# Rebalancing the per-step schedule of a four-layer channel-mixing kernel: part of the channel scaling moves to GpSimd, the tensor engine's products and transposes are reordered, and the sync queue's loads and moves are regated

A Trainium2 kernel in raw Bass, reviewed for correctness before it was run.

## The reference

~~~python
import numpy as np
import jax
import jax.numpy as jnp
def _softmax(x, axis=-1):
    return jax.nn.softmax(x, axis=axis)
def _gelu(x):
    return jax.nn.gelu(x, approximate=True)
def _silu(x):
    return jax.nn.silu(x)
def _sigmoid(x):
    return jax.nn.sigmoid(x)
def _layernorm(x, axis=-1, eps=1e-5):
    m = jnp.mean(x, axis=axis, keepdims=True)
    v = jnp.var(x, axis=axis, keepdims=True)
    return (x - m) / jnp.sqrt(v + eps)
def _scatter_add(tgt, idx, src, axis=0):
    return tgt.at[idx].add(src)
def _segment_sum(src, seg, n):
    return jax.ops.segment_sum(src, seg, n)
kernel_name = 'mk_conv_seq_d4_conv_nchw16_583793'
def setup_inputs(seed: int = 0):
    np.random.seed(seed)
    _w = jnp.asarray
    def _rec_inputs():
        import jax
        import jax.numpy as jnp
        _gk = jax.random.key(seed)
        x = -7.109e-05 + 0.9999 * jax.random.normal(jax.random.fold_in(_gk, 1), (1, 16, 2048, 2048), jnp.float32)
        return x
    x = _rec_inputs()
    def _L0_conv_setup():
        import jax, jax.numpy as jnp
        import numpy as np
        B, N, T, S = (1, 16, 2048, 2048)
        G, I = (1, 2)
        M = N // G
        key = jax.random.key(seed)
        ks = jax.random.split(key, 8)
        return {'inputs': jax.random.normal(ks[0], (B, N, T, S), dtype=jnp.float32), 'qw1': jax.random.normal(ks[1], (B, T, G, I, M), dtype=jnp.float32) * 0.05, 'qw2': jax.random.normal(ks[2], (B, T, G, I, M), dtype=jnp.float32) * 0.05, 'kw1': jax.random.normal(ks[3], (B, S, G, I, M), dtype=jnp.float32) * 0.05, 'kw2': jax.random.normal(ks[4], (B, S, G, I, M), dtype=jnp.float32) * 0.05, 'qdd': jax.random.normal(ks[5], (B, T, G, M), dtype=jnp.float32) * 0.05, 'kdd': jax.random.normal(ks[6], (B, S, G, M), dtype=jnp.float32) * 0.05, 'w': jax.random.normal(ks[7], (G, M, M), dtype=jnp.float32) * 0.02}
    _L0_conv_all = _L0_conv_setup()
    _L0_conv_in = {k: v for k, v in _L0_conv_all.items() if k in ('qw1', 'qw2', 'kw1', 'kw2', 'qdd', 'kdd', 'w', )}
    del _L0_conv_all
    def _L1_conv_setup():
        import jax, jax.numpy as jnp
        import numpy as np
        B, N, T, S = (1, 16, 2048, 2048)
        G, I = (1, 2)
        M = N // G
        key = jax.random.key(seed)
        ks = jax.random.split(key, 8)
        return {'inputs': jax.random.normal(ks[0], (B, N, T, S), dtype=jnp.float32), 'qw1': jax.random.normal(ks[1], (B, T, G, I, M), dtype=jnp.float32) * 0.05, 'qw2': jax.random.normal(ks[2], (B, T, G, I, M), dtype=jnp.float32) * 0.05, 'kw1': jax.random.normal(ks[3], (B, S, G, I, M), dtype=jnp.float32) * 0.05, 'kw2': jax.random.normal(ks[4], (B, S, G, I, M), dtype=jnp.float32) * 0.05, 'qdd': jax.random.normal(ks[5], (B, T, G, M), dtype=jnp.float32) * 0.05, 'kdd': jax.random.normal(ks[6], (B, S, G, M), dtype=jnp.float32) * 0.05, 'w': jax.random.normal(ks[7], (G, M, M), dtype=jnp.float32) * 0.02}
    _L1_conv_all = _L1_conv_setup()
    _L1_conv_in = {k: v for k, v in _L1_conv_all.items() if k in ('qw1', 'qw2', 'kw1', 'kw2', 'qdd', 'kdd', 'w', )}
    del _L1_conv_all
    def _L2_conv_setup():
        import jax, jax.numpy as jnp
        import numpy as np
        B, H, T, S = (1, 16, 2048, 2048)
        G, I = (1, 2)
        M = H // G
        key = jax.random.key(seed)
        ks = jax.random.split(key, 8)
        scale = 0.02
        return {'inputs': jax.random.normal(ks[0], (B, H, T, S), dtype=jnp.float32), 'w': jax.random.normal(ks[1], (G, M, M), dtype=jnp.float32) * scale, 'qw1': jax.random.normal(ks[2], (B, T, G, I, M), dtype=jnp.float32) * scale, 'qw2': jax.random.normal(ks[3], (B, T, G, I, M), dtype=jnp.float32) * scale, 'kw1': jax.random.normal(ks[4], (B, S, G, I, M), dtype=jnp.float32) * scale, 'kw2': jax.random.normal(ks[5], (B, S, G, I, M), dtype=jnp.float32) * scale, 'qdd': jax.random.normal(ks[6], (B, T, G, M), dtype=jnp.float32) * scale, 'kdd': jax.random.normal(ks[7], (B, S, G, M), dtype=jnp.float32) * scale}
    _L2_conv_all = _L2_conv_setup()
    _L2_conv_in = {k: v for k, v in _L2_conv_all.items() if k in ('w', 'qw1', 'qw2', 'kw1', 'kw2', 'qdd', 'kdd', )}
    del _L2_conv_all
    def _L3_conv_setup():
        import jax, jax.numpy as jnp
        import numpy as np
        B, N, T, S = (1, 16, 2048, 2048)
        G, I = (1, 2)
        M = N // G
        key = jax.random.key(seed)
        ks = jax.random.split(key, 8)
        return {'inputs': jax.random.normal(ks[0], (B, N, T, S), dtype=jnp.float32), 'qw1': jax.random.normal(ks[1], (B, T, G, I, M), dtype=jnp.float32) * 0.05, 'qw2': jax.random.normal(ks[2], (B, T, G, I, M), dtype=jnp.float32) * 0.05, 'kw1': jax.random.normal(ks[3], (B, S, G, I, M), dtype=jnp.float32) * 0.05, 'kw2': jax.random.normal(ks[4], (B, S, G, I, M), dtype=jnp.float32) * 0.05, 'qdd': jax.random.normal(ks[5], (B, T, G, M), dtype=jnp.float32) * 0.05, 'kdd': jax.random.normal(ks[6], (B, S, G, M), dtype=jnp.float32) * 0.05, 'w': jax.random.normal(ks[7], (G, M, M), dtype=jnp.float32) * 0.02}
    _L3_conv_all = _L3_conv_setup()
    _L3_conv_in = {k: v for k, v in _L3_conv_all.items() if k in ('qw1', 'qw2', 'kw1', 'kw2', 'qdd', 'kdd', 'w', )}
    del _L3_conv_all
    return {
        "x": x,
        "L0_conv_qw1": _L0_conv_in["qw1"],
        "L0_conv_qw2": _L0_conv_in["qw2"],
        "L0_conv_kw1": _L0_conv_in["kw1"],
        "L0_conv_kw2": _L0_conv_in["kw2"],
        "L0_conv_qdd": _L0_conv_in["qdd"],
        "L0_conv_kdd": _L0_conv_in["kdd"],
        "L0_conv_w": _L0_conv_in["w"],
        "L1_conv_qw1": _L1_conv_in["qw1"],
        "L1_conv_qw2": _L1_conv_in["qw2"],
        "L1_conv_kw1": _L1_conv_in["kw1"],
        "L1_conv_kw2": _L1_conv_in["kw2"],
        "L1_conv_qdd": _L1_conv_in["qdd"],
        "L1_conv_kdd": _L1_conv_in["kdd"],
        "L1_conv_w": _L1_conv_in["w"],
        "L2_conv_w": _L2_conv_in["w"],
        "L2_conv_qw1": _L2_conv_in["qw1"],
        "L2_conv_qw2": _L2_conv_in["qw2"],
        "L2_conv_kw1": _L2_conv_in["kw1"],
        "L2_conv_kw2": _L2_conv_in["kw2"],
        "L2_conv_qdd": _L2_conv_in["qdd"],
        "L2_conv_kdd": _L2_conv_in["kdd"],
        "L3_conv_qw1": _L3_conv_in["qw1"],
        "L3_conv_qw2": _L3_conv_in["qw2"],
        "L3_conv_kw1": _L3_conv_in["kw1"],
        "L3_conv_kw2": _L3_conv_in["kw2"],
        "L3_conv_qdd": _L3_conv_in["qdd"],
        "L3_conv_kdd": _L3_conv_in["kdd"],
        "L3_conv_w": _L3_conv_in["w"],
    }
def reference(x, L0_conv_qw1, L0_conv_qw2, L0_conv_kw1, L0_conv_kw2, L0_conv_qdd, L0_conv_kdd, L0_conv_w, L1_conv_qw1, L1_conv_qw2, L1_conv_kw1, L1_conv_kw2, L1_conv_qdd, L1_conv_kdd, L1_conv_w, L2_conv_w, L2_conv_qw1, L2_conv_qw2, L2_conv_kw1, L2_conv_kw2, L2_conv_qdd, L2_conv_kdd, L3_conv_qw1, L3_conv_qw2, L3_conv_kw1, L3_conv_kw2, L3_conv_qdd, L3_conv_kdd, L3_conv_w):
    import jax
    import jax.numpy as jnp
    def _L0_conv_ref(inputs, qw1, qw2, kw1, kw2, qdd, kdd, w):
        import jax, jax.numpy as jnp
        import numpy as np
        B, N, T, S = (1, 16, 2048, 2048)
        G, I = (1, 2)
        M = N // G
        b, n, t, s = inputs.shape
        g, m = (w.shape[0], w.shape[1])
        x = inputs.reshape(b, g, m, t, s)
        wi = w + jnp.eye(m, dtype=w.dtype)
        ret = jnp.einsum('BGMTS,GMN->BGNTS', x, wi)
        hq = jnp.einsum('BGMTS,BTGIM->BGITS', x, qw1)
        ret = ret + jnp.einsum('BGITS,BTGIM->BGMTS', hq, qw2)
        hk = jnp.einsum('BGMTS,BSGIM->BGITS', x, kw1)
        ret = ret + jnp.einsum('BGITS,BSGIM->BGMTS', hk, kw2)
        ret = ret + jnp.einsum('BGMTS,BTGM->BGMTS', x, qdd)
        ret = ret + jnp.einsum('BGMTS,BSGM->BGMTS', x, kdd)
        return ret.reshape(b, n, t, s)
    def _L1_conv_ref(inputs, qw1, qw2, kw1, kw2, qdd, kdd, w):
        import jax, jax.numpy as jnp
        import numpy as np
        B, N, T, S = (1, 16, 2048, 2048)
        G, I = (1, 2)
        M = N // G
        b, n, t, s = inputs.shape
        g, m = (w.shape[0], w.shape[1])
        x = inputs.reshape(b, g, m, t, s)
        wi = w + jnp.eye(m, dtype=w.dtype)
        ret = jnp.einsum('BGMTS,GMN->BGNTS', x, wi)
        hq = jnp.einsum('BGMTS,BTGIM->BGITS', x, qw1)
        ret = ret + jnp.einsum('BGITS,BTGIM->BGMTS', hq, qw2)
        hk = jnp.einsum('BGMTS,BSGIM->BGITS', x, kw1)
        ret = ret + jnp.einsum('BGITS,BSGIM->BGMTS', hk, kw2)
        ret = ret + jnp.einsum('BGMTS,BTGM->BGMTS', x, qdd)
        ret = ret + jnp.einsum('BGMTS,BSGM->BGMTS', x, kdd)
        return ret.reshape(b, n, t, s)
    def _L2_conv_ref(inputs, w, qw1, qw2, kw1, kw2, qdd, kdd):
        import jax, jax.numpy as jnp
        import numpy as np
        B, H, T, S = (1, 16, 2048, 2048)
        G, I = (1, 2)
        M = H // G
        b, h, t, s = inputs.shape
        x = inputs.reshape(b, G, h // G, t, s)
        wI = w + jnp.eye(w.shape[-1], dtype=w.dtype)
        ret = jnp.einsum('BGMTS,GMN->BGNTS', x, wI)
        hq = jnp.einsum('BGMTS,BTGIM->BGITS', x, qw1)
        ret = ret + jnp.einsum('BGITS,BTGIM->BGMTS', hq, qw2)
        hk = jnp.einsum('BGMTS,BSGIM->BGITS', x, kw1)
        ret = ret + jnp.einsum('BGITS,BSGIM->BGMTS', hk, kw2)
        ret = ret + x * qdd.transpose(0, 2, 3, 1)[:, :, :, :, None]
        ret = ret + x * kdd.transpose(0, 2, 3, 1)[:, :, :, None, :]
        return ret.reshape(b, h, t, s)
    def _L3_conv_ref(inputs, qw1, qw2, kw1, kw2, qdd, kdd, w):
        import jax, jax.numpy as jnp
        import numpy as np
        B, N, T, S = (1, 16, 2048, 2048)
        G, I = (1, 2)
        M = N // G
        b, n, t, s = inputs.shape
        g, m = (w.shape[0], w.shape[1])
        x = inputs.reshape(b, g, m, t, s)
        wi = w + jnp.eye(m, dtype=w.dtype)
        ret = jnp.einsum('BGMTS,GMN->BGNTS', x, wi)
        hq = jnp.einsum('BGMTS,BTGIM->BGITS', x, qw1)
        ret = ret + jnp.einsum('BGITS,BTGIM->BGMTS', hq, qw2)
        hk = jnp.einsum('BGMTS,BSGIM->BGITS', x, kw1)
        ret = ret + jnp.einsum('BGITS,BSGIM->BGMTS', hk, kw2)
        ret = ret + jnp.einsum('BGMTS,BTGM->BGMTS', x, qdd)
        ret = ret + jnp.einsum('BGMTS,BSGM->BGMTS', x, kdd)
        return ret.reshape(b, n, t, s)
    def _gn(v, G=8, eps=1e-5):
        B_, C_, H_, W_ = v.shape
        g = v.reshape(B_, G, C_ // G, H_, W_)
        m = jnp.mean(g, axis=(2, 3, 4), keepdims=True)
        s = jnp.var(g, axis=(2, 3, 4), keepdims=True)
        return ((g - m) / jnp.sqrt(s + eps)).reshape(v.shape)
    def _ln_c(v, eps=1e-6):
        m = jnp.mean(v, axis=1, keepdims=True)
        s = jnp.var(v, axis=1, keepdims=True)
        return (v - m) / jnp.sqrt(s + eps)
    def _ln_t(v, eps=1e-5):
        m = jnp.mean(v, axis=-1, keepdims=True)
        s = jnp.var(v, axis=-1, keepdims=True)
        return (v - m) / jnp.sqrt(s + eps)
    def _to_tokens(v):
        B_, C_, H_, W_ = v.shape
        return v.reshape(B_, C_, H_ * W_).transpose(0, 2, 1)
    def _from_tokens(t, like):
        B_, C_, H_, W_ = like.shape
        return t.transpose(0, 2, 1).reshape(B_, C_, H_, W_)
    x = _L0_conv_ref(x, L0_conv_qw1, L0_conv_qw2, L0_conv_kw1, L0_conv_kw2, L0_conv_qdd, L0_conv_kdd, L0_conv_w)
    x = _L1_conv_ref(x, L1_conv_qw1, L1_conv_qw2, L1_conv_kw1, L1_conv_kw2, L1_conv_qdd, L1_conv_kdd, L1_conv_w)
    x = _L2_conv_ref(x, L2_conv_w, L2_conv_qw1, L2_conv_qw2, L2_conv_kw1, L2_conv_kw2, L2_conv_qdd, L2_conv_kdd)
    x = _L3_conv_ref(x, L3_conv_qw1, L3_conv_qw2, L3_conv_kw1, L3_conv_kw2, L3_conv_qdd, L3_conv_kdd, L3_conv_w)
    return x
_drawn_inputs = setup_inputs
def setup_inputs(seed=0):
    import zlib
    import numpy as np
    out = dict(_drawn_inputs(seed))
    spreads = {}
    factors = {'L0_conv_qw1': 4.154,
     'L0_conv_qw2': 4.139,
     'L0_conv_kw1': 4.121,
     'L0_conv_kw2': 4.127,
     'L1_conv_qw1': 4.221,
     'L1_conv_qw2': 4.202,
     'L1_conv_kw1': 4.192,
     'L1_conv_kw2': 4.196,
     'L2_conv_qw1': 8.0,
     'L2_conv_qw2': 8.0,
     'L2_conv_kw1': 8.0,
     'L2_conv_kw2': 8.0,
     'L2_conv_qdd': 2.857,
     'L2_conv_kdd': 2.848,
     'L3_conv_qw1': 4.156,
     'L3_conv_qw2': 4.133,
     'L3_conv_kw1': 4.131,
     'L3_conv_kw2': 4.134}
    for name, (base, spread) in spreads.items():
        noise = np.random.default_rng([zlib.crc32(name.encode()), seed]).standard_normal(out[name].shape)
        drawn = base * np.exp(spread * noise) if base else spread * noise
        out[name] = jnp.asarray(drawn.astype(out[name].dtype))
    for name, factor in factors.items():
        out[name] = (out[name] * factor).astype(out[name].dtype)
    return out
~~~

## The kernel before

This version failed with a data race:

~~~text
RaceCondition: Single-core race (core 0)
WRITE(pixelsa) without proper synchronization with prior op READ(pixelsa) which is PE instruction #223, but this WRITE is only synchronized with PE instructions through #222. The current op is SDMA packets on HWDGE queue of SP (qSPDynamicHW) engines 0,1,2,3,4,5,6,7 (#67 on engine 0).
Prior Instruction I-1689 :  PE Matmult wait:S[by_t_copied]>=R[PE_tmp_1686] out=[dt.float32@tr_psum1_set:[[512, 128], [1, 128]]] in=[dt.float32@consts_set:[[176, 128], [1, 128]], dt.float32@pixelsa_set+12:[[4096, 128], [32, 128]]] start_tensor_calc=True stop_tensor_calc=True is_transpose=True tile_size=(128, 128) tile_position=(0, 0) 
Current Instruction I-232 :  SP DMACopy wait:S[bx_staged]>=R[SP_tmp_229] out=[dt.float32@pixelsa_set:[[4096, 8], [256, 16], [1, 256]]] in=[dt.float32@stage_set:[[2048, 128], [1, 1], [1, 256]]] queue=qSPDynamicHW mode=Copy oob_is_err=True cce_op=AluOpType.bypass single_packet=False ant_dge_precooked=False  update:S[bx_moved0]+=16
~~~

~~~python
from contextlib import ExitStack
import concourse.bass as bass
from concourse import mybir
F32 = mybir.dt.float32
ALU = mybir.AluOpType
ACT = mybir.ActivationFunctionType
P = 128
C = 16
L = 4
RANK = 2
T = S = 2048
G8 = P // C
TC = 256
SC = P
TG = TC // G8
SG = SC // G8
CHUNKS = T // TC
PAIRS = S // SC // 2
FREE = C * TC
BANK = 512
UNITS = FREE // BANK
AG = BANK // P
BG = BANK // TC
MIX_BANKS = 4
BX_BANKS = 2
TR_BANKS = 2
TR_LAG = 3
STAGE = 4
DMA = 16
HALF = 16
A_UNITS = L * TG // HALF
RAW = HALF * C * RANK
COEF = HALF * (RANK + 1)
KS = 2 * RANK * C + C
POOL_C = 12
HK_OPS = RANK * C
K2_OPS = RANK * C - POOL_C - 1
EARLY, FM0, FM2, EVERY, SC0, SC2, SCB, SCB2, BM0, BM2, BFIRST, AHEAD = 1, 6, 10, 3, 6, 3, 2, 2, 8, 5, 0, 2
V_SLOTS = 4
B_STEPS, A_STEPS = 4, 5
class Step:
    def __init__(self, it, k, ch, pr, first=False, last=False, chunk_end=False):
        self.it, self.k, self.ch, self.pr = it, k, ch, pr
        self.first, self.last, self.chunk_end = first, last, chunk_end
        self.has_m, self.has_e = not (last and k == 4), not first
        self.m_slot, self.e_slot = k % 2, (k + 1) % 2
        self.m_layer = 0 if k in (0, 1, 4) else 2
        self.e_layer = 1 if k in (1, 2) else 3
        self.parity = k % 2
        self.tr_extra = UNITS * {0: 0, 1: 1, 2: 2, 3: 4, 4: 6}[k]
        self.tr_new = UNITS if self.m_layer == 2 else 0
    def count(self, per_step, extra=0):
        return self.it * (4 * per_step) + (per_step * self.k + extra)
    def transposed(self, extra=0):
        return self.it * (6 * UNITS) + (self.tr_extra + extra)
    def pairs(self, per_pair, extra=0):
        return self.it * per_pair + extra
def build_program(nc, x_t, x_s, q_second, q_coef, k_second, k_coef, k_scalars, w, shapes, out):
    with ExitStack() as ctx:
        def sb(name, cols):
            return ctx.enter_context(nc.sbuf_tensor(name, [P, cols], F32))
        def sem(name):
            return ctx.enter_context(nc.semaphore(name))
        by_t = [sb(f"by_t{x}", FREE) for x in "ab"]
        by_s = [sb(f"by_s{x}", FREE) for x in "ab"]
        pixels = [sb(f"pixels{x}", FREE) for x in "ab"]
        stage = sb("stage", STAGE * BANK)
        a_table = [sb(f"a_table{l}", TG * P) for l in range(L)]
        b_table = [sb(f"b_table{j}", SG * P) for j in range(2)]
        b_second = [sb(f"b_second{j}", RAW) for j in range(2)]
        b_coef = [sb(f"b_coef{j}", COEF) for j in range(2)]
        a_second = [sb(f"a_second{j}", RAW) for j in range(2)]
        a_coef = [sb(f"a_coef{j}", COEF) for j in range(2)]
        rank_terms = sb("rank_terms", RAW)
        diag_terms = sb("diag_terms", HALF * C)
        compact = sb("compact", HALF * C)
        hk = sb("hk", 2 * RANK * TC)
        v = sb("v", V_SLOTS * TC)
        kscal = [sb(f"kscal{j}", KS) for j in range(2)]
        w_eye = sb("w_eye", L * C)
        consts = sb("consts", P + 2 * G8 + 2 * C)
        ident = consts[:, 0:P]
        same_t = consts[:, P:P + G8]
        same_s = consts[:, P + G8:P + 2 * G8]
        eye_t = consts[:, P + 2 * G8:P + 2 * G8 + C]
        eye_s = consts[:, P + 2 * G8 + C:]
        mix_psum = [ctx.enter_context(nc.psum_tensor(f"mix_psum{i}", [P, BANK], F32)) for i in range(MIX_BANKS)]
        bx_psum = [ctx.enter_context(nc.psum_tensor(f"bx_psum{i}", [P, BANK], F32)) for i in range(BX_BANKS)]
        tr_psum = [ctx.enter_context(nc.psum_tensor(f"tr_psum{i}", [P, BANK], F32)) for i in range(TR_BANKS)]
        consts_in = sem("consts_in")
        by_t_in = [sem(f"by_t_in_{x}") for x in "ab"]
        by_s_in = [sem(f"by_s_in_{x}") for x in "ab"]
        by_s_moved = [[sem(f"by_s_moved_{x}{u}") for u in range(UNITS)] for x in "ab"]
        bx_moved = [sem(f"bx_moved{j}") for j in range(STAGE)]
        stored = [sem(f"stored_{x}") for x in "ab"]
        b_raw_in = [sem(f"b_raw_in{j}") for j in range(2)]
        a_raw_in = [sem(f"a_raw_in{j}") for j in range(2)]
        kscal_in = [sem(f"kscal_in{j}") for j in range(2)]
        transposed = sem("transposed")
        bx_ready = sem("bx_ready")
        mixed = sem("mixed")
        by_t_copied = sem("by_t_copied")
        bx_staged = sem("bx_staged")
        scaled = sem("scaled")
        v_ready = sem("v_ready")
        hk_added = sem("hk_added")
        added = sem("added")
        k2_added = sem("k2_added")
        v_added = sem("v_added")
        e_complete = sem("e_complete")
        w_eye_ready = sem("w_eye_ready")
        a_table_step = sem("a_table_step")
        b_table_step = sem("b_table_step")
        b_built = sem("b_built")
        a_built = sem("a_built")
        block = ctx.enter_context(nc.Block())
        def channel(slot, c):
            return pixels[slot][:, c * TC:(c + 1) * TC]
        def pixel_unit(slot, u):
            return pixels[slot][:, :].rearrange("s (q g) -> s q g", g=TG)[:, :, u * AG:(u + 1) * AG]
        def hk_of(step, i):
            j = step.parity * RANK + i
            return hk[:, j * TC:(j + 1) * TC]
        def k1(step, i, c):
            j = i * C + c
            return kscal[step.parity][:, j:j + 1]
        def k2(step, i, c):
            j = (RANK + i) * C + c
            return kscal[step.parity][:, j:j + 1]
        def kdd(step, c):
            return kscal[step.parity][:, 2 * RANK * C + c:2 * RANK * C + c + 1]
        def for_all_steps(eng, body, prologue):
            prologue()
            def pair(ch, pr, chunk_end=False, last=False):
                it = eng.snap(ch * PAIRS + pr) if not (isinstance(ch, int) and isinstance(pr, int)) else ch * PAIRS + pr
                for k in (1, 2, 3, 4):
                    body(Step(it, k, ch, pr, last=last, chunk_end=chunk_end))
            with eng.Fori(0, CHUNKS - 1) as ch:
                with eng.Fori(0, PAIRS - 1) as pr:
                    pair(ch, pr)
                pair(ch, PAIRS - 1, chunk_end=True)
            with eng.Fori(0, PAIRS - 1) as pr:
                pair(CHUNKS - 1, pr)
            pair(CHUNKS - 1, PAIRS - 1, last=True)
        step0 = Step(0, 0, 0, 0, first=True)
        @block.sync
        def _(sp):
            def load_by_t(slot, it):
                nc.sync.dma_start(by_t[slot][:, :], x_t[bass.ds(it * 2 + slot, 1)].rearrange("a p f -> (a p) f")
                                  ).then_inc(by_t_in[slot], DMA)
            def load_by_s(slot, it):
                nc.sync.dma_start(by_s[slot][:, :], x_s[bass.ds(it * 2 + slot, 1)].rearrange("a p f -> (a p) f")
                                  ).then_inc(by_s_in[slot], DMA)
            def load_b_raw(parity, half_layer, slot, pr):
                j = (pr * 2 + slot) * 2 + half_layer
                src = k_second[bass.ds(j, 1)].rearrange("a s f -> (a s) f").unsqueeze(1).to_broadcast([G8, C, RAW])
                nc.sync.dma_start(b_second[parity][:, :], src).then_inc(b_raw_in[parity], DMA)
                nc.sync.dma_start(b_coef[parity][:, :], k_coef[bass.ds(j, 1)].rearrange("a p f -> (a p) f")
                                  ).then_inc(b_raw_in[parity], DMA)
            def load_kscal(parity, half_layer, slot, pr):
                j = (pr * 2 + slot) * 2 + half_layer
                nc.sync.dma_start(kscal[parity][:, :], k_scalars[bass.ds(j, 1)].rearrange("a p f -> (a p) f")
                                  ).then_inc(kscal_in[parity], DMA)
            def move_bx(st):
                m = st.m_slot
                for u in range(UNITS):
                    sp.wait_ge(bx_staged, st.count(UNITS, u + 1))
                    for h in range(BG):
                        g = u * BG + h
                        src = stage[:, (u % STAGE) * BANK + h * TC:(u % STAGE) * BANK + (h + 1) * TC]
                        dst = pixels[m][g * G8:(g + 1) * G8, :].rearrange("s (c t) -> s c t", c=C)
                        nc.sync.dma_start(dst, src).then_inc(bx_moved[u % STAGE], DMA)
            def move_by_s(st):
                e = st.e_slot
                for g in range(SG):
                    src = pixels[e][g * G8:(g + 1) * G8, :].rearrange("s (c t) -> s c t", c=C)
                    nc.sync.dma_start(by_s[e][:, g * TC:(g + 1) * TC], src).then_inc(by_s_moved[e][g // BG], DMA)
            def body(st):
                k = st.k
                nxt = 0 if st.chunk_end or st.last else st.pr + 1
                raw = {1: (1, 1, st.pr), 2: (0, 0, nxt), 3: (0, 1, nxt), 4: (1, 0, nxt)}[k]
                if k == 1 or (k <= 3 and not st.last):
                    sp.wait_ge(b_built, st.count(1, 1))
                    load_b_raw(st.parity, *raw)
                src = {1: (0, 1, st.pr), 2: (1, 0, st.pr), 3: (1, 1, st.pr), 4: (0, 0, nxt)}[k]
                if k < 4:
                    sp.wait_ge(hk_added, st.count(HK_OPS, 1 - HK_OPS))
                    load_kscal(1 - st.parity, *src)
                elif not st.last:
                    sp.wait_ge(stored[0], st.pairs(DMA, DMA))
                    load_kscal(1 - st.parity, *src)
                if st.has_m:
                    move_bx(st)
                if k >= 3 and not st.last:
                    e = st.e_slot
                    sp.wait_ge(bx_ready, st.count(UNITS))
                    load_by_s(e, st.it + 1)
                    sp.wait_ge(mixed, st.count(2 * UNITS))
                    load_by_t(e, st.it + 1)
                sp.wait_ge(e_complete, st.count(1))
                if st.e_layer == 1:
                    move_by_s(st)
                else:
                    nc.sync.dma_start(out[bass.ds(st.it * 2 + st.e_slot, 1)].rearrange("a p f -> (a p) f"),
                                      pixels[st.e_slot][:, :]).then_inc(stored[st.e_slot], DMA)
                if k == 4:
                    sp.wait_ge(stored[1], st.pairs(DMA, DMA))
                    if st.last:
                        sp.wait_ge(stored[0], st.pairs(DMA, DMA))
                    else:
                        load_b_raw(st.parity, *raw)
            def prologue():
                nc.sync.dma_start(consts[:, :], shapes).then_inc(consts_in, DMA)
                nc.sync.dma_start(w_eye[:, :], w.unsqueeze(1).to_broadcast([C, G8, L * C])).then_inc(consts_in, DMA)
                load_b_raw(0, 0, 0, 0)
                load_b_raw(1, 0, 1, 0)
                load_kscal(1, 0, 0, 0)
                load_by_s(0, 0)
                load_by_t(0, 0)
                load_by_s(1, 0)
                load_by_t(1, 0)
                sp.wait_ge(b_built, 1)
                load_b_raw(0, 1, 0, 0)
                move_bx(step0)
            for_all_steps(sp, body, prologue)
        @block.tensor
        def _(pe):
            def transpose_unit(st, slot, first_unit, u):
                pe.wait_ge(by_t_copied, st.transposed(first_unit + u + 1))
                for g in range(AG):
                    src = pixel_unit(slot, u)[:, :, g]
                    last = nc.tensor.matmul(tr_psum[u % TR_BANKS][:, g * P:(g + 1) * P], src, ident,
                                            is_transpose=True, start=True, stop=True)
                last.then_inc(transposed, 1)
            def b_products(st, before=None, between=None):
                m, m_layer_2 = st.m_slot, st.m_layer == 2
                if not m_layer_2:
                    pe.wait_ge(by_s_in[m], (st.pairs(DMA, DMA * (2 if st.k == 4 else 1))))
                pe.wait_ge(b_built, st.count(1, 1))
                for u in range(UNITS):
                    if before:
                        before(u)
                    if m_layer_2:
                        pe.wait_ge(by_s_moved[m][u], st.pairs(BG * DMA, BG * DMA))
                    if not (st.first and u < BX_BANKS):
                        pe.wait_ge(bx_staged, st.count(UNITS, u + 1 - BX_BANKS))
                    for h in range(BG):
                        g = u * BG + h
                        last = nc.tensor.matmul(bx_psum[u % BX_BANKS][:, h * TC:(h + 1) * TC],
                                                b_table[st.parity][:, g * P:(g + 1) * P],
                                                by_s[m][:, g * TC:(g + 1) * TC], start=True, stop=True)
                    last.then_inc(bx_ready, 1)
                    if between:
                        between(u)
            def a_product_unit(st, slot, layer, unit0, tr_unit, u):
                if tr_unit is not None:
                    pe.wait_ge(by_t_copied, st.transposed(tr_unit + u + 1 + TR_BANKS))
                if not (st.first and u < MIX_BANKS):
                    pe.wait_ge(added, st.count(2 * UNITS, unit0 + u + 1 - MIX_BANKS))
                for g in range(AG):
                    j = u * AG + g
                    last = nc.tensor.matmul(mix_psum[u % MIX_BANKS][:, g * P:(g + 1) * P],
                                            by_t[slot][:, j * P:(j + 1) * P],
                                            a_table[layer][:, j * P:(j + 1) * P], start=True, stop=True)
                last.then_inc(mixed, 1)
            def wait_a_table(st, layer, next_chunk=False):
                pe.wait_ge(a_built, st.ch * A_UNITS + (A_UNITS * next_chunk + 2 * (layer + 1)))
            def m_products(st, tr_unit):
                for u in range(UNITS + TR_LAG):
                    if u < UNITS:
                        a_product_unit(st, st.m_slot, st.m_layer, 0, tr_unit, u)
                    if u >= TR_LAG:
                        pe.wait_ge(added, st.count(2 * UNITS, u - TR_LAG + 1))
                        transpose_unit(st, st.m_slot, st.tr_new, u - TR_LAG)
            def body(st):
                def e_products(units):
                    for u in units:
                        a_product_unit(st, st.e_slot, st.e_layer, -UNITS, -UNITS, u)
                wait_a_table(st, st.e_layer)
                e_products(range(MIX_BANKS))
                rest = list(range(MIX_BANKS, UNITS))
                def some_e_products(count):
                    e_products([rest.pop(0) for _ in range(min(count, len(rest)))])
                if st.m_layer == 2:
                    pe.wait_ge(e_complete, st.count(1, -1))
                    for u in range(AHEAD):
                        transpose_unit(st, st.m_slot, 0, u)
                def transposes(u):
                    if u + AHEAD < UNITS:
                        transpose_unit(st, st.m_slot, 0, u + AHEAD)
                if st.has_m:
                    b_products(st, transposes if st.m_layer == 2 else None,
                               lambda u: some_e_products(1 if u >= (BM2 if st.m_layer == 2 else BM0) else 0))
                some_e_products(UNITS)
                if st.has_m:
                    wait_a_table(st, st.m_layer, next_chunk=st.chunk_end and st.k == 4)
                    if st.m_layer == 0:
                        pe.wait_ge(by_t_in[st.m_slot], st.pairs(DMA, DMA * (2 if st.k == 4 else 1)))
                    m_products(st, 0 if st.m_layer == 2 else None)
            def prologue():
                pe.wait_ge(consts_in, 2 * DMA)
                b_products(step0)
                wait_a_table(step0, 0)
                pe.wait_ge(by_t_in[0], DMA)
                m_products(step0, None)
            for_all_steps(pe, body, prologue)
        @block.scalar
        def _(act):
            def copy_transpose(st, slot, first_unit, u):
                act.wait_ge(transposed, st.transposed(first_unit + u + 1))
                nc.scalar.activation(by_t[slot][:, u * BANK:(u + 1) * BANK], tr_psum[u % TR_BANKS][:, :],
                                     ACT.Copy).then_inc(by_t_copied, 1)
            def stage_bx(st, u):
                act.wait_ge(bx_ready, st.count(UNITS, u + 1))
                if not (st.first and u < STAGE):
                    act.wait_ge(bx_moved[u % STAGE], st.count(2 * BG * DMA, (u // STAGE) * BG * DMA))
                nc.scalar.activation(stage[:, (u % STAGE) * BANK:(u % STAGE + 1) * BANK], bx_psum[u % BX_BANKS][:, :],
                                     ACT.Copy).then_inc(bx_staged, 1)
            def scale_by_kdd(st, c):
                act.wait_ge(hk_added, st.count(HK_OPS, RANK * (c + 1) - HK_OPS))
                ch = channel(st.e_slot, c)
                nc.scalar.activation(ch, ch, ACT.Copy, scale=kdd(st, c)).then_inc(scaled, 1)
            def body(st):
                act.wait_ge(kscal_in[st.parity], st.pairs(2 * DMA, DMA * {1: 1, 2: 1, 3: 2, 4: 2}[st.k]))
                channels = list(range(C))
                def scale_some(count):
                    for _ in range(min(count, len(channels))):
                        scale_by_kdd(st, channels.pop(0))
                scale_some(SC2 if st.m_layer == 2 else SC0)
                if st.m_layer == 2:
                    for u in range(AHEAD):
                        copy_transpose(st, st.m_slot, 0, u)
                        scale_some(1)
                if st.has_m:
                    for u in range(UNITS):
                        if st.m_layer == 2 and u + AHEAD < UNITS:
                            copy_transpose(st, st.m_slot, 0, u + AHEAD)
                        stage_bx(st, u)
                        scale_some(SCB if st.m_layer == 0 else SCB2)
                scale_some(C)
                products = list(range(POOL_C))
                def multiply_some(count):
                    for _ in range(min(count, len(products))):
                        c = products.pop(0)
                        if c == 0:
                            act.wait_ge(hk_added, st.count(HK_OPS))
                        act.wait_ge(v_added, st.count(POOL_C, c + 1 - POOL_C))
                        j = c % V_SLOTS
                        nc.scalar.activation(v[:, j * TC:(j + 1) * TC], hk_of(st, 1), ACT.Copy,
                                             scale=k2(st, 1, c)).then_inc(v_ready, 1)
                multiply_some(POOL_C)
                if st.has_m:
                    for u in range(UNITS):
                        copy_transpose(st, st.m_slot, st.tr_new, u)
            def prologue():
                act.sem_inc(by_t_copied, TR_BANKS)
                for u in range(UNITS):
                    stage_bx(step0, u)
                for u in range(UNITS):
                    copy_transpose(step0, 0, 0, u)
            for_all_steps(act, body, prologue)
        @block.vector
        def _(dve):
            def add_mixed(st, slot, unit0, u):
                dve.wait_ge(mixed, st.count(2 * UNITS, unit0 + u + 1))
                dst = pixel_unit(slot, u)
                src = mix_psum[u % MIX_BANKS][:, :].rearrange("s (g q) -> s q g", g=AG)
                nc.vector.tensor_tensor(dst, src, dst, ALU.add).then_inc(added, 1)
            def bx_in_pixels(st):
                for j in range(STAGE):
                    dve.wait_ge(bx_moved[j], st.count(2 * BG * DMA, 2 * BG * DMA))
            def body(st):
                e = st.e_slot
                dve.wait_ge(kscal_in[st.parity], st.pairs(2 * DMA, DMA * {1: 1, 2: 1, 3: 2, 4: 2}[st.k]))
                dve.wait_ge(added, st.count(2 * UNITS, -UNITS))
                for i in range(RANK):
                    nc.vector.tensor_scalar(out=hk_of(st, i), in0=channel(e, 0), scalar1=k1(st, i, 0), scalar2=None,
                                            op0=ALU.mult).then_inc(hk_added, 1)
                for c in range(1, C):
                    for i in range(RANK):
                        dve.wait_ge(hk_added, st.count(HK_OPS, RANK * (c - 1) + i + 1 - HK_OPS))
                        nc.vector.scalar_tensor_tensor(out=hk_of(st, i), in0=channel(e, c), scalar=k1(st, i, c),
                                                       in1=hk_of(st, i), op0=ALU.mult, op1=ALU.add
                                                       ).then_inc(hk_added, 1)
                dve.wait_ge(scaled, st.count(C))
                for u in range(UNITS):
                    add_mixed(st, e, -UNITS, u)
                dve.wait_ge(hk_added, st.count(HK_OPS))
                dve.wait_ge(added, st.count(2 * UNITS))
                def add_term(c, i):
                    return nc.vector.scalar_tensor_tensor(out=channel(e, c), in0=hk_of(st, i), scalar=k2(st, i, c),
                                                          in1=channel(e, c), op0=ALU.mult, op1=ALU.add)
                units = list(range(UNITS)) if st.has_m else []
                def add_mixed_some(count):
                    if units and len(units) == UNITS:
                        bx_in_pixels(st)
                    for _ in range(min(count, len(units))):
                        add_mixed(st, st.m_slot, 0, units.pop(0))
                for c in range(C):
                    add_term(c, 0).then_inc(k2_added, 1)
                    first = FM2 if st.m_layer == 2 else FM0
                    if c >= first and (c - first) % EVERY == 0:
                        add_mixed_some(1)
                for c in range(POOL_C, C - 1):
                    dve.wait_ge(k2_added, st.count(K2_OPS, c + 1 - K2_OPS))
                    add_term(c, 1).then_inc(k2_added, 1)
                    add_mixed_some(EARLY)
                dve.wait_ge(k2_added, st.count(K2_OPS))
                dve.wait_ge(v_added, st.count(POOL_C, V_SLOTS))
                add_term(C - 1, 1).then_inc(e_complete, 1)
                add_mixed_some(UNITS)
            def prologue():
                bx_in_pixels(step0)
                for u in range(UNITS):
                    add_mixed(step0, 0, 0, u)
            for_all_steps(dve, body, prologue)
        @block.gpsimd
        def _(pool):
            def build_compact(second, coef, eye, w, step, before):
                grid = compact[:, :].rearrange("p (g c) -> p g c", c=C)
                diag = diag_terms[:, :].rearrange("p (g c) -> p g c", c=C)
                terms = rank_terms[:, :].rearrange("p (g i c) -> p g i c", i=RANK, c=C)
                nc.gpsimd.tensor_tensor(
                    rank_terms[:, :].rearrange("p (g c) -> p g c", c=C),
                    second[:, :].rearrange("p (g c) -> p g c", c=C),
                    coef[:, 0:HALF * RANK].unsqueeze(2).to_broadcast([P, HALF * RANK, C]), ALU.mult).then_inc(step, 1)
                pool.wait_ge(step, before + 1)
                nc.gpsimd.tensor_tensor(grid, terms[:, :, 0, :], terms[:, :, 1, :], ALU.add).then_inc(step, 1)
                nc.gpsimd.tensor_tensor(
                    diag, eye.unsqueeze(1).to_broadcast([P, HALF, C]),
                    coef[:, HALF * RANK:].unsqueeze(2).to_broadcast([P, HALF, C]), ALU.mult).then_inc(step, 1)
                pool.wait_ge(step, before + 3)
                nc.gpsimd.tensor_tensor(grid, grid, diag, ALU.add).then_inc(step, 1)
                pool.wait_ge(step, before + 4)
                if w is not None:
                    nc.gpsimd.tensor_tensor(grid, grid, w.unsqueeze(1).to_broadcast([P, HALF, C]),
                                            ALU.add).then_inc(step, 1)
                    pool.wait_ge(step, before + 5)
                return grid
            def build_b_table(parity, before):
                grid = build_compact(b_second[parity], b_coef[parity], eye_s, None, b_table_step, before)
                nc.gpsimd.tensor_tensor(
                    b_table[parity][:, :].rearrange("p (g s c) -> p g s c", s=G8, c=C),
                    grid.unsqueeze(2).to_broadcast([P, HALF, G8, C]),
                    same_s.unsqueeze(1).unsqueeze(3).to_broadcast([P, HALF, G8, C]), ALU.mult).then_inc(b_built, 1)
            def build_a_half(layer, half, before):
                build_compact(a_second[half], a_coef[half], eye_t, w_eye[:, layer * C:(layer + 1) * C],
                              a_table_step, before)
                nc.gpsimd.tensor_tensor(
                    a_table[layer][:, half * HALF * P:(half + 1) * HALF * P].rearrange("p (g t) -> p g t", t=G8),
                    compact[:, :].unsqueeze(2).to_broadcast([P, HALF * C, G8]),
                    same_t.unsqueeze(1).to_broadcast([P, HALF * C, G8]), ALU.mult).then_inc(a_built, 1)
            def build_b(st):
                par = 1 - st.parity
                loads = {0: 1, 1: 2, 2: 2, 3: 3, 4: 3}[st.k]
                pool.wait_ge(b_raw_in[par], st.pairs(2 * 2 * DMA, loads * 2 * DMA))
                pool.wait_ge(b_built, st.count(1, 1))
                halves = {1: 0, 2: 0, 3: 2, 4: 4}[st.k] if st.chunk_end else 0
                if st.first:
                    pool.wait_ge(a_built, 2)
                else:
                    pool.wait_ge(a_built, st.ch * A_UNITS + (A_UNITS + halves))
                    pool.wait_ge(bx_ready, st.count(UNITS))
                build_b_table(par, st.count(B_STEPS, B_STEPS))
            def load_a_raw(ch, layer, half):
                j = (ch * L + layer) * 2 + half
                src = q_second[bass.ds(j, 1)].to_broadcast([C, G8, RAW])
                nc.gpsimd.dma_start(a_second[half][:, :], src).then_inc(a_raw_in[half], DMA)
                nc.gpsimd.dma_start(a_coef[half][:, :], q_coef[bass.ds(j, 1)].rearrange("a p f -> (a p) f")
                                    ).then_inc(a_raw_in[half], DMA)
            def build_a(ch, layer, b_tables, free=None):
                for half in range(2):
                    if not (isinstance(ch, int) and ch == 0 and layer == 0):
                        pool.wait_ge(a_built, ch * A_UNITS + (2 * layer + half - 1))
                    load_a_raw(ch, layer, half)
                pool.wait_ge(b_built, b_tables)
                if free is not None:
                    pool.wait_ge(*free)
                for half in range(2):
                    pool.wait_ge(a_raw_in[half], ch * (L * 2 * DMA) + (layer + 1) * 2 * DMA)
                    if half or layer or not (isinstance(ch, int) and ch == 0):
                        pool.wait_ge(a_built, ch * A_UNITS + (2 * layer + half))
                    build_a_half(layer, half, ch * (A_UNITS * A_STEPS) + (2 * layer + half) * A_STEPS)
            def add_v(st):
                for c in range(POOL_C):
                    pool.wait_ge(v_ready, st.count(POOL_C, c + 1 - POOL_C))
                    pool.wait_ge(k2_added, st.count(K2_OPS, c + 1 - K2_OPS))
                    ch = channel(st.e_slot, c)
                    j = c % V_SLOTS
                    term = nc.gpsimd.tensor_tensor(ch, ch, v[:, j * TC:(j + 1) * TC], ALU.add)
                    term.then_inc(v_added, 1)
            def body(st):
                if not (st.last and st.k >= 3) and BFIRST:
                    build_b(st)
                add_v(st)
                if not (st.last and st.k >= 3) and not BFIRST:
                    build_b(st)
                if st.chunk_end and st.k >= 2:
                    layer = st.k - 2
                    build_a(st.ch + 1, layer, st.count(1, 2), (mixed, st.count(2 * UNITS, -UNITS)))
                    if layer == 2:
                        build_a(st.ch + 1, 3, st.count(1, 2), (mixed, st.count(2 * UNITS)))
            def prologue():
                pool.sem_inc(v_added, V_SLOTS)
                pool.wait_ge(consts_in, 2 * DMA)
                w_rows = w_eye[:, :].rearrange("p (l c) -> p l c", c=C)
                nc.gpsimd.tensor_tensor(w_rows, w_rows, eye_t.unsqueeze(1).to_broadcast([P, L, C]),
                                        ALU.add).then_inc(w_eye_ready, 1)
                pool.wait_ge(b_raw_in[0], 2 * DMA)
                build_b_table(0, 0)
                pool.wait_ge(w_eye_ready, 1)
                build_a(0, 0, 1)
                build_b(step0)
                for layer in (1, 2, 3):
                    build_a(0, layer, 2)
            for_all_steps(pool, body, prologue)
MATMUL_LAYERS, ELEMENT_LAYERS = (0, 2), (1, 3)
def kernel(**inputs):
    import numpy as np
    import concourse.bacc as bacc
    from concourse.bass_utils import run_bass_kernel_spmd
    def per_layer(name):
        return [np.asarray(inputs[f"L{l}_conv_{name}"]) for l in range(L)]
    stiles, halves = S // SC, TG // HALF
    x = np.asarray(inputs["x"]).reshape(C, T, S)
    x_t = x.reshape(C, CHUNKS, G8, TG, stiles, SC).transpose(1, 4, 0, 2, 3, 5).reshape(-1, P, FREE)
    x_s = x.reshape(C, CHUNKS, TC, stiles, SG, G8).transpose(1, 3, 5, 0, 4, 2).reshape(-1, P, FREE)
    q1 = np.stack([a.reshape(CHUNKS, G8, halves, HALF, RANK, C) for a in per_layer("qw1")], 1)
    q2 = np.stack([a.reshape(CHUNKS, G8, halves, HALF, RANK, C) for a in per_layer("qw2")], 1)
    qd = np.stack([a.reshape(CHUNKS, G8, halves, HALF, C) for a in per_layer("qdd")], 1)
    q_second = q2.transpose(0, 1, 3, 2, 4, 5, 6).reshape(-1, G8, RAW)
    q_coef = np.concatenate([q1.transpose(0, 1, 3, 6, 2, 4, 5).reshape(-1, P, HALF * RANK),
                             qd.transpose(0, 1, 3, 5, 2, 4).reshape(-1, P, HALF)], 2)
    k1, k2, kd = per_layer("kw1"), per_layer("kw2"), per_layer("kdd")
    m1 = np.stack([k1[l].reshape(stiles, SG, G8, RANK, C) for l in MATMUL_LAYERS], 1)
    m2 = np.stack([k2[l].reshape(stiles, SG, G8, RANK, C) for l in MATMUL_LAYERS], 1)
    md = np.stack([kd[l].reshape(stiles, SG, G8, C) for l in MATMUL_LAYERS], 1)
    k_second = m2.transpose(0, 1, 3, 2, 4, 5).reshape(-1, G8, RAW)
    k_coef = np.concatenate([m1.transpose(0, 1, 3, 5, 2, 4).reshape(-1, P, SG * RANK),
                             md.transpose(0, 1, 3, 4, 2).reshape(-1, P, SG)], 2)
    k_scalars = np.stack([np.concatenate([k1[l].reshape(stiles, SC, RANK * C), k2[l].reshape(stiles, SC, RANK * C),
                                          kd[l].reshape(stiles, SC, C)], 2) for l in ELEMENT_LAYERS], 1)
    k_scalars = k_scalars.reshape(-1, P, KS)
    w = np.stack([a.reshape(C, C) for a in per_layer("w")], 1).reshape(C, L * C)
    p = np.arange(P)[:, None]
    shapes = np.concatenate([p == np.arange(P), p % G8 == np.arange(G8), p // C == np.arange(G8),
                             p // G8 == np.arange(C), p % C == np.arange(C)], 1).astype(np.float32)
    nc = bacc.Bacc("TRN2", target_bir_lowering=False, num_devices=1)
    arrays, args = {}, []
    for name, a in (("x_t", x_t), ("x_s", x_s), ("q_second", q_second), ("q_coef", q_coef), ("k_second", k_second),
                    ("k_coef", k_coef), ("k_scalars", k_scalars), ("w", w), ("shapes", shapes)):
        arrays[name] = np.ascontiguousarray(a)
        args.append(nc.dram_tensor(name, a.shape, F32, kind="ExternalInput").ap())
    args.append(nc.dram_tensor("out", (CHUNKS * stiles, P, FREE), F32, kind="ExternalOutput").ap())
    build_program(nc, *args)
    result = run_bass_kernel_spmd(nc, [arrays], core_ids=[0]).results[0]["out"]
    return result.reshape(CHUNKS, stiles, SC, C, TC).transpose(3, 0, 4, 1, 2).reshape(1, C, T, S)
~~~

## The change

The change spreads the elementwise layer's work more evenly. GpSimd multiplies channels 8 to 15 by `kdd` and ScalarE keeps channels 0 to 7, with a new `pool_scaled` semaphore telling VectorE when the second half is done. On the tensor engine, five old-pixel transposes run ahead of the B products, and the A products of the elementwise layer start after the fourth B unit. The sync queue waits for all eight old-pixel transposes before it refills the B coefficients and moves B results into the pixel buffer, which closes the race reported for the previous version.

~~~diff
--- before.py
+++ after.py
@@ -34,9 +34,15 @@
 KS = 2 * RANK * C + C
 POOL_C = 12
 HK_OPS = RANK * C
 K2_OPS = RANK * C - POOL_C - 1
-EARLY, FM0, FM2, EVERY, SC0, SC2, SCB, SCB2, BM0, BM2, BFIRST, AHEAD = 1, 6, 10, 3, 6, 3, 2, 2, 8, 5, 0, 2
+POOL_SCALED = range(8, C)
+OLD_AHEAD = 5
+E_AFTER = 3
+E_FROM = {0: UNITS, 2: 4}
+SCALE_PER_UNIT = {0: 2, 2: 1}
+ADD_FROM = {0: 6, 2: 8}
+ADD_EVERY = 2
 V_SLOTS = 4
 B_STEPS, A_STEPS = 4, 5
 class Step:
     def __init__(self, it, k, ch, pr, first=False, last=False, chunk_end=False):
@@ -101,8 +107,9 @@
         mixed = sem("mixed")
         by_t_copied = sem("by_t_copied")
         bx_staged = sem("bx_staged")
         scaled = sem("scaled")
+        pool_scaled = sem("pool_scaled")
         v_ready = sem("v_ready")
         hk_added = sem("hk_added")
         added = sem("added")
         k2_added = sem("k2_added")
@@ -178,20 +185,24 @@
             def body(st):
                 k = st.k
                 nxt = 0 if st.chunk_end or st.last else st.pr + 1
                 raw = {1: (1, 1, st.pr), 2: (0, 0, nxt), 3: (0, 1, nxt), 4: (1, 0, nxt)}[k]
-                if k == 1 or (k <= 3 and not st.last):
+                if k == 1:
+                    move_bx(st)
                     sp.wait_ge(b_built, st.count(1, 1))
                     load_b_raw(st.parity, *raw)
+                elif k <= 3:
+                    sp.wait_ge(transposed, st.transposed(UNITS))
+                    load_b_raw(st.parity, *raw)
                 src = {1: (0, 1, st.pr), 2: (1, 0, st.pr), 3: (1, 1, st.pr), 4: (0, 0, nxt)}[k]
+                if k == 4 and not st.last:
+                    sp.wait_ge(stored[0], st.pairs(DMA, DMA))
+                    load_kscal(1 - st.parity, *src)
+                if st.has_m and k != 1:
+                    move_bx(st)
                 if k < 4:
                     sp.wait_ge(hk_added, st.count(HK_OPS, 1 - HK_OPS))
                     load_kscal(1 - st.parity, *src)
-                elif not st.last:
-                    sp.wait_ge(stored[0], st.pairs(DMA, DMA))
-                    load_kscal(1 - st.parity, *src)
-                if st.has_m:
-                    move_bx(st)
                 if k >= 3 and not st.last:
                     e = st.e_slot
                     sp.wait_ge(bx_ready, st.count(UNITS))
                     load_by_s(e, st.it + 1)
@@ -206,8 +217,10 @@
                 if k == 4:
                     sp.wait_ge(stored[1], st.pairs(DMA, DMA))
                     if st.last:
                         sp.wait_ge(stored[0], st.pairs(DMA, DMA))
+                        for j in range(2):
+                            sp.wait_ge(b_raw_in[j], st.pairs(2 * 2 * DMA, 3 * 2 * DMA))
                     else:
                         load_b_raw(st.parity, *raw)
             def prologue():
                 nc.sync.dma_start(consts[:, :], shapes).then_inc(consts_in, DMA)
@@ -275,23 +288,24 @@
             def body(st):
                 def e_products(units):
                     for u in units:
                         a_product_unit(st, st.e_slot, st.e_layer, -UNITS, -UNITS, u)
-                wait_a_table(st, st.e_layer)
-                e_products(range(MIX_BANKS))
-                rest = list(range(MIX_BANKS, UNITS))
+                rest = list(range(UNITS))
                 def some_e_products(count):
+                    if count and len(rest) == UNITS:
+                        wait_a_table(st, st.e_layer)
                     e_products([rest.pop(0) for _ in range(min(count, len(rest)))])
                 if st.m_layer == 2:
                     pe.wait_ge(e_complete, st.count(1, -1))
-                    for u in range(AHEAD):
+                    for u in range(OLD_AHEAD):
                         transpose_unit(st, st.m_slot, 0, u)
                 def transposes(u):
-                    if u + AHEAD < UNITS:
-                        transpose_unit(st, st.m_slot, 0, u + AHEAD)
+                    if u + OLD_AHEAD < UNITS:
+                        transpose_unit(st, st.m_slot, 0, u + OLD_AHEAD)
                 if st.has_m:
                     b_products(st, transposes if st.m_layer == 2 else None,
-                               lambda u: some_e_products(1 if u >= (BM2 if st.m_layer == 2 else BM0) else 0))
+                               lambda u: some_e_products(MIX_BANKS if u == E_AFTER else
+                                                         1 if u >= E_FROM[st.m_layer] else 0))
                 some_e_products(UNITS)
                 if st.has_m:
                     wait_a_table(st, st.m_layer, next_chunk=st.chunk_end and st.k == 4)
                     if st.m_layer == 0:
@@ -321,23 +335,23 @@
                 ch = channel(st.e_slot, c)
                 nc.scalar.activation(ch, ch, ACT.Copy, scale=kdd(st, c)).then_inc(scaled, 1)
             def body(st):
                 act.wait_ge(kscal_in[st.parity], st.pairs(2 * DMA, DMA * {1: 1, 2: 1, 3: 2, 4: 2}[st.k]))
-                channels = list(range(C))
+                channels = [c for c in range(C) if c not in POOL_SCALED]
                 def scale_some(count):
                     for _ in range(min(count, len(channels))):
                         scale_by_kdd(st, channels.pop(0))
-                scale_some(SC2 if st.m_layer == 2 else SC0)
+                scale_some(2)
                 if st.m_layer == 2:
-                    for u in range(AHEAD):
+                    for u in range(OLD_AHEAD):
                         copy_transpose(st, st.m_slot, 0, u)
                         scale_some(1)
                 if st.has_m:
                     for u in range(UNITS):
-                        if st.m_layer == 2 and u + AHEAD < UNITS:
-                            copy_transpose(st, st.m_slot, 0, u + AHEAD)
+                        if st.m_layer == 2 and u + OLD_AHEAD < UNITS:
+                            copy_transpose(st, st.m_slot, 0, u + OLD_AHEAD)
                         stage_bx(st, u)
-                        scale_some(SCB if st.m_layer == 0 else SCB2)
+                        scale_some(SCALE_PER_UNIT[st.m_layer])
                 scale_some(C)
                 products = list(range(POOL_C))
                 def multiply_some(count):
                     for _ in range(min(count, len(products))):
@@ -381,9 +395,10 @@
                         dve.wait_ge(hk_added, st.count(HK_OPS, RANK * (c - 1) + i + 1 - HK_OPS))
                         nc.vector.scalar_tensor_tensor(out=hk_of(st, i), in0=channel(e, c), scalar=k1(st, i, c),
                                                        in1=hk_of(st, i), op0=ALU.mult, op1=ALU.add
                                                        ).then_inc(hk_added, 1)
-                dve.wait_ge(scaled, st.count(C))
+                dve.wait_ge(scaled, st.count(C - len(POOL_SCALED)))
+                dve.wait_ge(pool_scaled, st.count(len(POOL_SCALED)))
                 for u in range(UNITS):
                     add_mixed(st, e, -UNITS, u)
                 dve.wait_ge(hk_added, st.count(HK_OPS))
                 dve.wait_ge(added, st.count(2 * UNITS))
@@ -397,15 +412,14 @@
                     for _ in range(min(count, len(units))):
                         add_mixed(st, st.m_slot, 0, units.pop(0))
                 for c in range(C):
                     add_term(c, 0).then_inc(k2_added, 1)
-                    first = FM2 if st.m_layer == 2 else FM0
-                    if c >= first and (c - first) % EVERY == 0:
+                    since = c - ADD_FROM[st.m_layer]
+                    if since >= 0 and since % ADD_EVERY == 0:
                         add_mixed_some(1)
                 for c in range(POOL_C, C - 1):
                     dve.wait_ge(k2_added, st.count(K2_OPS, c + 1 - K2_OPS))
                     add_term(c, 1).then_inc(k2_added, 1)
-                    add_mixed_some(EARLY)
                 dve.wait_ge(k2_added, st.count(K2_OPS))
                 dve.wait_ge(v_added, st.count(POOL_C, V_SLOTS))
                 add_term(C - 1, 1).then_inc(e_complete, 1)
                 add_mixed_some(UNITS)
@@ -489,12 +503,16 @@
                     j = c % V_SLOTS
                     term = nc.gpsimd.tensor_tensor(ch, ch, v[:, j * TC:(j + 1) * TC], ALU.add)
                     term.then_inc(v_added, 1)
             def body(st):
-                if not (st.last and st.k >= 3) and BFIRST:
-                    build_b(st)
+                pool.wait_ge(kscal_in[st.parity], st.pairs(2 * DMA, DMA * {1: 1, 2: 1, 3: 2, 4: 2}[st.k]))
+                pool.wait_ge(transposed, st.transposed())
+                for c in POOL_SCALED:
+                    pool.wait_ge(hk_added, st.count(HK_OPS, RANK * (c + 1) - HK_OPS))
+                    ch = channel(st.e_slot, c)
+                    nc.gpsimd.tensor_tensor(ch, ch, kdd(st, c).to_broadcast([P, TC]), ALU.mult).then_inc(pool_scaled, 1)
                 add_v(st)
-                if not (st.last and st.k >= 3) and not BFIRST:
+                if not (st.last and st.k >= 3):
                     build_b(st)
                 if st.chunk_end and st.k >= 2:
                     layer = st.k - 2
                     build_a(st.ch + 1, layer, st.count(1, 2), (mixed, st.count(2 * UNITS, -UNITS)))
~~~

## The check

The check is the build for the chip, then a run in the instruction-level simulator with its race detector on. The run must end, and the outputs must be finite and agree with the reference within bounds. The ways it can end:

A. it passes
B. a data race: two accesses to the same memory (SBUF, PSUM or DRAM) that nothing orders, a PSUM bank conflict among them
C. a semaphore race: a wait that different increments can meet, or an increment or clear that is not ordered with a wait and can change what the wait sees
D. deadlock or hang: instructions wait on each other for ever, whether the build finds the cycle, the simulator stops, or the run times out
E. NaN or inf turns up in an output or on the way
F. wrong values: finite, but they differ from the reference by more than the check allows
G. a read of memory that was never written or still holds another tile's data, or an access out of bounds
H. the build refuses the kernel: no space, an operand or instruction that the hardware rules do not allow, or a check of the builder such as low-precision accumulation
I. the chip stops the program with an error

## The review, before the run

**`pixels[m]`, the earlier race (riskiest).** `move_bx` writes whole rows of eight partitions, while every transpose unit reads all 128 partitions. All eight old transposes must therefore finish before the first move.
- For k=2 and 3, `sp.wait_ge(transposed, st.transposed(UNITS))` now precedes `move_bx`. Step k's transposes start at 16 (k=2) and 32 (k=3), plus 48 per pair, so adding 8 covers exactly the old units.
- The `move_by_s` reads of the same rows are covered unit by unit. `bx_staged` follows `bx_ready`, and PE waits for `by_s_moved[m][u]` before B unit u.
- For k=1, the `stored[1]` wait at the end of the previous k=4 protects the slot. For k=4, `stored[0]` is awaited before `move_bx`.

**`b_second` and `b_coef` refill.** For k=2 and 3 the direct `b_built` wait is gone. PE waits `b_built >= count(1, 1)` on entering `b_products`, and transposes 5 to 7 come after that wait. `transposed(UNITS)` therefore implies that the table for step k was built.

**`b_raw_in` counts.**
- The last pair now issues two loads that nobody consumes. Parity 0 holds 64 from the prologue plus 64 per pair, and the last k=2 adds 32.
- Parity 1 holds 32 plus 64 per pair, and the last k=1 and k=3 add 64. Both reach `it*64 + 96`, which is the final wait.
- The thresholds in `build_b` (64, 64, 96, 96) still match.

**GpSimd scaling of `pixels[e]`.**
- PE's new transposes from step k-1 are closed by `pool.wait_ge(transposed, st.transposed())`.
- VectorE's reads of channel c are closed by `hk_added` at the previous total plus `2*(c+1)`.
- VectorE's following adds wait for `pool_scaled` at 8 per step. ScalarE's `scaled` is also 8 per step: 2+5+1 on layer 2, 2+2+2+2 on layer 0, and 2 then 6 on the final step.
- GpSimd's later `add_v` on channels 8 to 11 is ordered through `k2_added`, so it does not rely on GpSimd program order between instructions.

**`kscal` with its new reader.** The next overwrite waits for the first `hk_added` of the following step, or for `stored[0]` at k=4. Both come after VectorE's `pool_scaled` wait. GpSimd waits on `kscal_in` itself before reading.

**PE order and PSUM.**
- `mixed` still counts eight e units and then eight m units. `mix_psum` reuse waits on `added`, `tr_psum` on `by_t_copied`, and `bx_psum` on `bx_staged`.
- E units 0 to 3 need only the previous step's adds. Unit 4 needs VectorE's first e add, which needs eight ScalarE scales (done after `stage_bx(0)` on layer 2 and `stage_bx(2)` on layer 0) and GpSimd.
- `wait_a_table` still runs before the first e product, including in the last step with no m work.

**Deadlock.**
- SP at k=2 waits for transposes 5 to 7. These need only ScalarE copies, the finished `move_by_s` and GpSimd's previous build. PE does not need SP's moves until staging unit 4, and SP is past the wait by then.
- VectorE takes at most five m units before `e_complete`. Product 4 precedes transpose 2, the first one to need a new ScalarE copy. That copy waits on `v_added` through channel 7, and hence on `k2_added` of 8, which VectorE reaches after m unit 0 at most.
- GpSimd's previous `build_b` needs loads from an earlier SP step. The chunk-end `build_a` waits only on products that precede it or on e products that its own scaling has already released.

**Stage and `by_t`.** `bx_moved` advances 64 per slot per step, which matches the waits. A new copy into `by_t` unit u follows product u by three units of lag.

**Shapes and numerics.** `kdd(...).to_broadcast([P, TC])` is a zero-step free-axis read, as the table builders already use. The product is the same fp32 multiply as before. One semaphore is added and SBUF use does not change.

Least trust goes to the transitive ordering that replaced direct waits on SP, together with the new GpSimd link in VectorE's critical chain. Both close on paper.

Chances: A 0.85, B 0.05, C 0.02, D 0.03, E 0.005, F 0.025, G 0.005, H 0.01, I 0.005.

Forecast: A

## The result

The version passed the check.

## Why

The check passed, so every access below was ordered in the simulated run. The only other run shown is the version before, and no run with a single line left out is shown, so the slips below are read from the code and not run.

**The reported race.** The earlier error names `pixelsa`, a write from `move_bx` and PE instruction #223, with order only through #222.
- Counting PE matmuls from the start gives 80 in the prologue and 112 in step k=1. In k=2 come 16 for the first four e units, 8 for two transpose units, 4 for transpose unit 2 and 2 for B unit 0.
- The sum is 222. So #222 carries `bx_ready` for B unit 0, and #223 is the first transpose of unit 3.
- The source offset 12 (3 × `AG`) and `tr_psum1` agree.

The old move therefore knew only of transposes issued before B unit 0. Each transpose reads all 128 partitions, so a move into eight of them hits every later unit.

Running five ahead does not cure this: `transposes(0)` adds unit 5, and units 6 and 7 still follow B unit 0. The cure is `sp.wait_ge(transposed, st.transposed(UNITS))` before `move_bx` at k=2 and k=3. Its bases, 16 and 32 plus 48 per pair, count all earlier transposes, so adding 8 means exactly the old units.

**The removed `b_built` wait.** The same line now also guards `load_b_raw`. PE executes `pe.wait_ge(b_built, st.count(1, 1))` on entering `b_products`, and units 5 to 7 are transposed after it. `OLD_AHEAD = 8` would put all transposes before that wait, and the refill could overtake GpSimd's read of `b_second` (not run).

**No cycle.** On PE, transpose 7 stands before B unit 2. ScalarE first needs a move of this step in `stage_bx(4)`. With `OLD_AHEAD = 0`, transpose 7 would stand after B unit 6. B unit 6 waits for `stage_bx(4)`, which waits for SP's first moves, which wait for transpose 7 (not run).

**GpSimd as a new writer of `pixels[e]`.** ScalarE needs no wait on PE here, because its own `copy_transpose` calls of the previous step come first in its queue. GpSimd has no such history, so `pool.wait_ge(transposed, st.transposed())` supplies it. `hk_added` alone would follow the previous adds but not the transposes after them, leaving a race with PE (not run). VectorE's reads of channel c are closed by the `hk_added` wait, and its adds by `pool_scaled` at 8 per step. Channels 8 to 11 in `add_v` are ordered through `k2_added`.

**`kscal`.** Its refill waits for the next step's first `hk_added`, or for `stored[0]` at k=4. Both follow VectorE's wait on `pool_scaled`, so GpSimd's read is over. A VectorE wait on `scaled` alone, at 8 per step, would let the adds pass GpSimd's scaling (not run); the refill would still come after `v_added`, which GpSimd raises after its scaling.

**Counts at the end.** The last pair now issues two raw loads that nobody uses. Parity 0 totals 64 + 64·it + 32 and parity 1 totals 32 + 64·it + 64. Both equal the final wait, `it*64 + 96`.

The evidence does not show whether the earlier version had further faults behind its first race, nor whether the new schedule is faster.

## On a chip

The pass leaves open the time this schedule takes on a chip: the Trainium skill's SBUF page says a VectorE instruction with two SBUF inputs and a GpSimd instruction that reads SBUF exclude each other, and the new GpSimd scaling can run beside such VectorE instructions. That concerns speed rather than order. Nothing shown compares the fp32 matmul results of a chip with the simulator's.

## The review in hindsight

The forecast was right. The step that decided it was treating each transpose unit as a reader of all 128 partitions, so that "All eight old transposes must therefore finish before the first move", and then checking the wait value against `tr_extra` for k=2 and k=3.

The second good step was not to accept the lost `b_built` wait. The review found its replacement in PE's program order, "transposes 5 to 7 come after that wait", and counted the two extra raw loads to the final `it*64 + 96`.

One thing could have been firmer. The review did not match the printed error to a unit. The offset 12, `tr_psum1` and the numbers 222 and 223 place it at transpose unit 3 just after B unit 0 in k=2, which would have shown directly that units 6 and 7 remain exposed without the new wait.

## What to carry to other kernels

When a DMA overwrites some partitions of a buffer that another engine reads across all partitions, order the first write after the last such read, and count that read's semaphore from the start of the kernel. When a direct wait is replaced by one that implies it, find the instruction order that carries the implication and the constant that would break it. When work moves to another engine, list the orderings the old engine had from its own queue, because the new engine does not inherit them and each needs a wait on the new engine that gives or implies it.
